# A change to a kernel

A Trainium2 kernel in raw Bass. Each change is traced through the code before it is run; then its result is given, and at the end why.

## The inputs

From the reference program:

~~~python
kernel_name = 'mk_seq_postln_d2_jaxref_r4_781a82'
~~~

The reference program's inputs, by name, type and shape:

~~~text
L0_attn_x: float32 [8, 512, 256]
L0_attn_in_proj_w: float32 [1024, 256]
L0_attn_conv_w: float32 [512, 1, 4]
L0_attn_conv_b: float32 [512]
L0_attn_x_proj_w: float32 [257, 512]
L0_attn_dt_proj_w: float32 [512, 1]
L0_attn_dt_proj_b: float32 [512]
L0_attn_A_log: float32 [1, 128]
L0_attn_norm_w: float32 [512]
L0_attn_out_proj_w: float32 [256, 512]
L0_ffn_w1_w: float32 [1024, 256]
L0_ffn_w1_s: float32 [1024]
L0_ffn_w2_w: float32 [1024, 256]
L0_ffn_w2_s: float32 [1024]
L0_ffn_h1_w: float32 [1024, 1024]
L0_ffn_h1_s: float32 [1024]
L0_ffn_h2_w: float32 [1024, 1024]
L0_ffn_h2_s: float32 [1024]
L0_ffn_w3_w: float32 [256, 1024]
L0_ffn_w3_s: float32 [256]
L1_attn_w_qkv: float32 [768, 256]
L1_attn_w_swiglu: float32 [512, 256]
L1_attn_w_out: float32 [256, 256]
L1_ffn_gate_w: float32 [256, 8]
L1_ffn_fc_w: float32 [8, 256, 1024]
L1_ffn_proj_w: float32 [8, 1024, 256]
~~~

## The kernel

This version passes the check below. Parts that the changes do not touch are left out, as marked.

~~~python
from contextlib import ExitStack
import concourse.bass as bass
from concourse import mybir
import numpy as np
F32 = mybir.dt.float32
BF16 = mybir.dt.bfloat16
U32 = mybir.dt.uint32
ALU = mybir.AluOpType
ACT = mybir.ActivationFunctionType
P = 128
BATCH, SEQ, DIM = 8, 512, 256
INNER = 512
STATE = 128
TAPS = 4
HID = 1024
EXPERTS = 8
TT = SEQ // P
KD = DIM // P
KI = INNER // P
KH = HID // P
PARTS = 3
BLK = 32
BANK = 512
LN_EPS = 1e-5
RMS_EPS = 1.1920929e-07
FIRST = 1
def hold(eng, passed):
    eng.sem_inc(passed, 1)
def project_phase(nc, bank, d):
    with ExitStack() as ctx:
        def sb(name, shape, dt=F32):
            return ctx.enter_context(nc.sbuf_tensor(name, shape, dt))
        counts = []
        def sem(name):
            counts.append(ctx.enter_context(nc.semaphore(name)))
            return counts[-1]
        def dma_sem(name):
            return ctx.enter_context(nc.semaphore(name))
# ... lines 39 to 88 left out
        def _(sp):
            for q in counts:
                sp.sem_inc(q, FIRST)
            for dst, src in ((wx, "wxT"), (wbc, "wbcT"), (cw, "conv_w"), (cb, "conv_b"),
                             (dtw, "dt_w"), (dtb, "dt_b"), (ident, "ident")):
                sp.dma_start(dst[:], d[src]).then_inc(w_in, 16)
            with sp.Fori(0, BATCH // 2) as pair:
                for h in range(2):
                    s = pair * 2 + h
                    for c in range(2):
                        sp.wait_ge(bc_cp, FIRST + s * 2 + c + 1)
                        sp.dma_start(d["BC"][s * 2 + c], bc[:, c]).then_inc(bc_out, 16)
                    for i in range(TT):
                        n = s * TT + i
                        sp.wait_ge(hi_ok, FIRST + n * 2 + 2)
                        sp.wait_ge(mid_ok, FIRST + n * 2 + 2)
                        sp.wait_ge(lo_ok, FIRST + n * 2 + 2)
                        for v in range(2):
                            for c in range(PARTS):
                                sp.dma_start(d["STEP"][v, c, n],
                                             part[:, i % 2, v, c]).then_inc(part_out, 16)
                        if i == 0:
                            sp.wait_ge(bc_out, 16 * 2 * (s + 1))
                            sp.sem_inc(bc_free, 1)
                        sp.wait_ge(part_out, 16 * 2 * PARTS * (n + 1))
                        sp.sem_inc(part_free, 1)
        @block.gpsimd
        def _(pool):
            with pool.Fori(0, BATCH // 2) as pair:
                for h in range(2):
                    s = pair * 2 + h
                    pool.wait_ge(xi_ps, FIRST + s * KI)
                    pool.dma_start(xT[:, h], d["xT"][s]).then_inc(x_in, 16)
        @block.tensor
        def _(pe):
            pe.wait_ge(w_in, 16 * 7)
            with pe.Fori(0, BATCH // 2) as pair:
                for h in range(2):
                    s = pair * 2 + h
                    pe.wait_ge(x_in, 16 * (s + 1))
                    pe.wait_ge(val_ok, FIRST + s * 2 * TT)
                    for e in range(KI):
                        for k in range(KD):
                            mm = pe.matmul(bank[:, e], wx[:, k, e * P:(e + 1) * P], xT[:, h, k],
                                           start=(k == 0), stop=(k == KD - 1))
                        mm.then_inc(xi_ps, 1)
                    pe.wait_ge(xc_ok, FIRST + (s + 1) * KI)
                    pe.wait_ge(bc_cp, FIRST + s * 2)
                    for c in range(2):
                        for k in range(KI):
                            mm = pe.matmul(bank[:, 4 + c], wbc[:, k, 1 + c * STATE:1 + (c + 1) * STATE],
                                           xc[:, k], start=(k == 0), stop=(k == KI - 1))
                        mm.then_inc(bc_ps, 1)
                    pe.wait_ge(r_cp, FIRST + s)
                    for i in range(TT):
                        for k in range(KI):
                            mm = pe.matmul(bank[:, 6, i:i + 1], xc[:, k, i * P:(i + 1) * P], wbc[:, k, 0:1],
                                           start=(k == 0), stop=(k == KI - 1))
                    mm.then_inc(r_ps, 1)
                    pe.wait_ge(xi_cp, FIRST + (s + 1) * KI)
                    for i in range(TT):
                        for k in range(KI):
                            mm = pe.transpose(bank[:, i, k * P:(k + 1) * P], xc[:, k, i * P:(i + 1) * P],
                                              ident[:])
                        mm.then_inc(u_ps, 1)
        @block.scalar
        def _(act):
            with act.Fori(0, BATCH // 2) as pair:
                for h in range(2):
                    s = pair * 2 + h
                    act.wait_ge(pad0, FIRST + 1)
                    act.wait_ge(tap, FIRST + s * KI * TAPS)
                    for e in range(KI):
                        act.wait_ge(xi_ps, FIRST + s * KI + e + 1)
                        act.activation(xpad[:, e, TAPS - 1:], bank[:, e], ACT.Copy).then_inc(xi_cp, 1)
                    act.wait_ge(u_ps, FIRST + s * TT)
                    for e in range(KI):
                        act.wait_ge(tap, FIRST + (s * KI + e + 1) * TAPS)
                        act.activation(xc[:, e], conv[:, e], ACT.Silu).then_inc(xc_ok, 1)
                    act.wait_ge(bc_free, FIRST + s)
                    for c in range(2):
                        act.wait_ge(bc_ps, FIRST + s * 2 + c + 1)
                        act.activation(bc[:, c], bank[:, 4 + c], ACT.Copy).then_inc(bc_cp, 1)
                    for i in range(TT):
                        n, j = s * TT + i, i % 2
                        act.wait_ge(pre_ok, FIRST + n + 1)
                        act.activation(mag[:, j], pre[:, j], ACT.Abs).then_inc(abs_ok, 1)
                        act.wait_ge(abs_ok, FIRST + n + 1)
                        act.activation(mag[:, j], mag[:, j], ACT.Exp, scale=-1.0).then_inc(exp_ok, 1)
                        act.wait_ge(one_ok, FIRST + n + 1)
                        act.activation(lnw[:, j], one[:, j], ACT.Ln).then_inc(ln_ok, 1)
                        act.wait_ge(part_free, FIRST + n)
                        for v in range(2):
                            act.wait_ge(val_ok, FIRST + n * 2 + v + 1)
                            act.activation(part[:, j, v, 0], val[:, j, v], ACT.Copy).then_inc(hi_ok, 1)
                        for v in range(2):
                            act.wait_ge(rest_ok, FIRST + n * 2 + v + 1)
                            act.activation(part[:, j, v, 1], rest[:, j, v], ACT.Copy).then_inc(mid_ok, 1)
        @block.vector
        def _(dve):
            dve.memset(xpad[:, :, 0:TAPS - 1], 0.0).then_inc(pad0, 1)
            dve.wait_ge(w_in, 16 * 7)
            dve.wait_ge(pad0, FIRST + 1)
            with dve.Fori(0, BATCH // 2) as pair:
                for h in range(2):
                    s = pair * 2 + h
                    dve.wait_ge(xc_ok, FIRST + s * KI)
                    for e in range(KI):
                        dve.wait_ge(xi_cp, FIRST + s * KI + e + 1)
                        for t in range(TAPS):
                            at = (s * KI + e) * TAPS + t
                            if t == 0:
                                dve.tensor_scalar(conv[:, e], xpad[:, e, 0:SEQ], cw[:, e, 0:1], cb[:, e:e + 1],
                                                  ALU.mult, ALU.add).then_inc(tap, 1)
                            else:
                                dve.wait_ge(tap, FIRST + at)
                                dve.scalar_tensor_tensor(out=conv[:, e], in0=xpad[:, e, t:t + SEQ],
                                                         scalar=cw[:, e, t:t + 1], in1=conv[:, e],
                                                         op0=ALU.mult, op1=ALU.add).then_inc(tap, 1)
                    dve.wait_ge(r_ps, FIRST + s + 1)
                    dve.tensor_copy(r[:, :], bank[:, 6, 0:TT]).then_inc(r_cp, 1)
                    dve.wait_ge(r_cp, FIRST + s + 1)
                    for i in range(TT):
                        n, j = s * TT + i, i % 2
                        dve.scalar_tensor_tensor(out=pre[:, j], in0=dtw[:], scalar=r[:, i:i + 1], in1=dtb[:],
                                                 op0=ALU.mult, op1=ALU.add).then_inc(pre_ok, 1)
                        dve.wait_ge(exp_ok, FIRST + n + 1)
                        dve.tensor_scalar(one[:, j], mag[:, j], 1.0, None, ALU.add).then_inc(one_ok, 1)
                        dve.wait_ge(one_ok, FIRST + n + 1)
                        dve.wait_ge(ln_ok, FIRST + n + 1)
                        dve.scalar_tensor_tensor(out=mag[:, j], in0=one[:, j], scalar=-1.0, in1=mag[:, j],
                                                 op0=ALU.add, op1=ALU.subtract).then_inc(err_ok, 1)
                        dve.wait_ge(err_ok, FIRST + n + 1)
                        dve.tensor_tensor(lnw[:, j], lnw[:, j], mag[:, j], ALU.subtract).then_inc(log_ok, 1)
                        dve.wait_ge(log_ok, FIRST + n + 1)
                        dve.wait_ge(hi_ok, FIRST + n * 2)
                        dve.scalar_tensor_tensor(out=val[:, j, 0], in0=pre[:, j], scalar=0.0, in1=lnw[:, j],
                                                 op0=ALU.max, op1=ALU.add).then_inc(val_ok, 1)
                        dve.wait_ge(val_ok, FIRST + n * 2 + 1)
                        dve.wait_ge(u_ps, FIRST + n + 1)
                        dve.tensor_tensor(val[:, j, 1], val[:, j, 0], bank[:, i], ALU.mult).then_inc(val_ok, 1)
                        for v in range(2):
                            dve.wait_ge(hi_ok, FIRST + n * 2 + v + 1)
                            dve.wait_ge(val_ok, FIRST + n * 2 + v + 1)
                            dve.tensor_tensor(rest[:, j, v], val[:, j, v], part[:, j, v, 0],
                                              ALU.subtract).then_inc(rest_ok, 1)
                        for v in range(2):
                            dve.wait_ge(mid_ok, FIRST + n * 2 + v + 1)
                            dve.wait_ge(rest_ok, FIRST + n * 2 + v + 1)
                            dve.tensor_tensor(part[:, j, v, 2], rest[:, j, v], part[:, j, v, 1],
                                              ALU.subtract).then_inc(lo_ok, 1)
PAIRS = BATCH // 2
GROUP = 4
ROUND = 2 * BLK
UNITS = 2 * BLK
POOL_COLS = 320
DT_BANKS, V_BANKS = 2, 4
A_SLOTS = 4
H_SLOTS = 2 * 2 * GROUP
CREDIT = 2 * UNITS
def scan_phase(nc, bank, d):
    with ExitStack() as ctx:
        def sb(name, shape, dt=F32):
            return ctx.enter_context(nc.sbuf_tensor(name, shape, dt))
        def sem(name):
            return ctx.enter_context(nc.semaphore(name))
        pick = sb("s_pick", [P, BLK, P], BF16)
        a_log = sb("s_a_log", [P, 1])
        a_neg = sb("s_a_neg", [P, 2])
        step = sb("s_step", [P, 2, 2, 2, INNER], BF16)
        bcol = sb("s_bcol", [P, 2, 2, BLK])
        ccol = sb("s_ccol", [P, 2, 2, BLK])
        cdiag = sb("s_cdiag", [P, 2, 2, GROUP, BLK // GROUP, 32])
        decay = sb("s_decay", [P, A_SLOTS, INNER])
        kept = sb("s_kept", [P, 2, INNER])
        h = sb("s_h", [P, H_SLOTS, INNER])
        y = sb("s_y", [P, 2, INNER])
        w_in = sem("s_w_in")
        zeroed = sem("s_zeroed")
        a_ok = sem("s_a_ok")
        in_blk = [sem("s_in_blk0"), sem("s_in_blk1")]
        diag_ok = sem("s_diag_ok")
        dt_ps = sem("s_dt_ps")
        v_ps = sem("s_v_ps")
        decay_ok = sem("s_decay_ok")
        pool_kept = sem("s_pool_kept")
        dve_kept = sem("s_dve_kept")
        h_ok = sem("s_h_ok")
        h_zero = sem("s_h_zero")
        read_ok = sem("s_read_ok")
        y_cp = sem("s_y_cp")
        y_out = sem("s_y_out")
        passed = sem("s_passed")
        sp_passed = sem("s_sp_passed")
        block = ctx.enter_context(nc.Block())
        DT0, V0, Y0 = 0, DT_BANKS, DT_BANKS + V_BANKS
        def units(pair, it):
            return pair * (SEQ * 2) + it * (ROUND * 2)
        def groups(pair, it):
            return pair * (SEQ * 2 // GROUP) + it * (ROUND * 2 // GROUP)
        def blocks(pair, it):
            return pair * (SEQ // BLK * 2) + it * 4
        @block.sync
        def _(sp):
            sp.dma_start(pick[:], d["pick"]).then_inc(w_in, 16)
            sp.dma_start(a_log[:], d["A_log"]).then_inc(w_in, 16)
            sp.wait_ge(zeroed, 2)
            with sp.Fori(0, PAIRS) as pair:
                with sp.Fori(0, SEQ // ROUND) as it:
                    u0 = units(pair, it)
                    for k in range(2):
                        sp.wait_ge(h_ok, u0 + CREDIT + (k + 1) * UNITS - 2 * UNITS)
                        hold(sp, sp_passed)
                        sp.wait_ge(diag_ok, blocks(pair, it) + CREDIT + 2 * k + 2 - 4)
                        hold(sp, sp_passed)
                        for b in range(2):
                            s = pair * 2 + b
                            t0 = it * 2 + k
                            for v in range(2):
                                for c in range(PARTS):
                                    sp.dma_start(step[c * BLK:(c + 1) * BLK, k, b, v],
                                                 d["STEP_BLK"][v, c, s * (SEQ // BLK) + t0]).then_inc(in_blk[k], 16)
                            for c, dst in ((0, bcol), (1, ccol)):
                                sp.dma_start(dst[:, k, b],
                                             d["BC"][s * 2 + c, :, bass.ds(it * ROUND + k * BLK, BLK)]
                                             ).then_inc(in_blk[k], 16)
        IN_ONE = 2 * (2 * PARTS + 2) * 16
        @block.tensor
        def _(pe):
            pe.sem_inc(read_ok, CREDIT)
            pe.wait_ge(w_in, 32)
            with pe.Fori(0, PAIRS) as pair:
                with pe.Fori(0, SEQ // ROUND) as it:
                    u0, g0 = units(pair, it), groups(pair, it)
                    blk0 = pair * (SEQ // ROUND) + it
                    def read_out(k, g, b):
                        last = k * UNITS + (g * GROUP + GROUP - 1) * 2 + b
                        pe.wait_ge(h_ok, u0 + CREDIT + last + 1)
                        if g == 0:
                            pe.wait_ge(y_cp, blocks(pair, it) + CREDIT + 2 * k + b + 1 - 2)
                        for q in range(GROUP):
                            slot = (2 * (g * GROUP + q) + b) % H_SLOTS
                            mm = pe.matmul(bank[q * 32:(q + 1) * 32, Y0 + b], cdiag[:, k, b, q, g],
                                           h[:, slot], start=(g == 0), stop=(g == BLK // GROUP - 1))
                        mm.then_inc(read_ok, 1)
                    for k in range(2):
                        pe.wait_ge(in_blk[k], (blk0 + 1) * IN_ONE)
                        pe.wait_ge(diag_ok, blocks(pair, it) + CREDIT + 2 * k + 2)
                        for t in range(BLK):
                            for b in range(2):
                                u = k * UNITS + 2 * t + b
                                pe.wait_ge(decay_ok, u0 + CREDIT + u + 1 - DT_BANKS)
                                pe.matmul(bank[:, DT0 + u % DT_BANKS], pick[:, t], step[:, k, b, 0],
                                          start=True, stop=True).then_inc(dt_ps, 1)
                                pe.wait_ge(h_ok, u0 + CREDIT + u + 1 - V_BANKS)
                                pe.matmul(bank[:, V0 + u % V_BANKS], pick[:, t], step[:, k, b, 1],
                                          start=True, stop=True).then_inc(v_ps, 1)
                            g = t // GROUP
                            if t % GROUP == 1 and (k or g):
                                read_out(k if g else 0, g - 1 if g else BLK // GROUP - 1, 0)
                            if t % GROUP == 2 and (k or g):
                                read_out(k if g else 0, g - 1 if g else BLK // GROUP - 1, 1)
                    read_out(1, BLK // GROUP - 1, 0)
                    read_out(1, BLK // GROUP - 1, 1)
        @block.scalar
        def _(act):
            act.sem_inc(decay_ok, CREDIT)
            act.sem_inc(y_cp, CREDIT)
            act.dma_start(a_neg[:, 0:1], d["A_log"]).then_inc(y_out, 16)
            act.wait_ge(y_out, 16)
            act.wait_ge(w_in, 32)
            act.activation(a_neg[:, 0:1], a_log[:], ACT.Exp).then_inc(a_ok, 1)
            act.wait_ge(a_ok, 1)
            act.activation(a_neg[:, 1:2], a_neg[:, 0:1], ACT.Copy, scale=-1.0).then_inc(a_ok, 1)
            act.wait_ge(a_ok, 2)
            with act.Fori(0, PAIRS) as pair:
                with act.Fori(0, SEQ // ROUND) as it:
                    u0, g0 = units(pair, it), groups(pair, it)
                    y0 = blocks(pair, it)
                    def y_copy(k, b):
                        act.wait_ge(read_ok, g0 + CREDIT + (k + 1) * (UNITS // GROUP) - (1 - b))
                        act.wait_ge(y_out, 16 + 16 * GROUP * (y0 + 2 * k + b))
                        act.activation(y[:, b], bank[:, Y0 + b], ACT.Copy).then_inc(y_cp, 1)
                        act.wait_ge(y_cp, y0 + CREDIT + 2 * k + b + 1)
                        s = pair * 2 + b
                        for q in range(GROUP):
                            act.dma_start(d["Y_BLK"][s * (SEQ // BLK) + it * 2 + k, q],
                                          y[q * 32:q * 32 + BLK // GROUP, b]).then_inc(y_out, 16)
                    for u in range(2 * UNITS):
                        act.wait_ge(dt_ps, u0 + u + 1)
                        act.wait_ge(pool_kept, u0 + CREDIT + u + 1 - A_SLOTS)
                        act.wait_ge(dve_kept, u0 + CREDIT + u + 1 - A_SLOTS)
                        act.activation(decay[:, u % A_SLOTS], bank[:, DT0 + u % DT_BANKS], ACT.Exp,
                                       scale=a_neg[:, 1:2]).then_inc(decay_ok, 1)
                        if u == UNITS + 10:
                            y_copy(0, 0)
                        if u == UNITS + 12:
                            y_copy(0, 1)
                    y_copy(1, 0)
                    y_copy(1, 1)
            act.wait_ge(y_out, 16 + 16 * GROUP * BATCH * (SEQ // BLK))
        def kept_waits(eng, pair, u0, u):
            eng.wait_ge(decay_ok, u0 + CREDIT + u + 1)
            eng.wait_ge(h_ok, u0 + CREDIT + u + 1 - 2)
            if u < 2:
                eng.wait_ge(h_zero, (pair + 1) * 2)
        @block.gpsimd
        def _(pool):
            pool.memset(step[:], 0.0).then_inc(zeroed, 1)
            pool.memset(cdiag[:], 0.0).then_inc(zeroed, 1)
            pool.sem_inc(pool_kept, CREDIT)
            pool.sem_inc(diag_ok, CREDIT)
            with pool.Fori(0, PAIRS) as pair:
                with pool.Fori(0, SEQ // ROUND) as it:
                    u0, g0 = units(pair, it), groups(pair, it)
                    blk0 = pair * (SEQ // ROUND) + it
                    def diagonals(k):
                        pool.wait_ge(in_blk[k], (blk0 + 1) * IN_ONE)
                        pool.wait_ge(zeroed, 2)
                        pool.wait_ge(read_ok, g0 + CREDIT + (k + 1) * (UNITS // GROUP) - 2 * (UNITS // GROUP))
                        for b in range(2):
                            flat = cdiag[:, k, b].rearrange("p q c m -> p q (c m)")
                            hold(pool, passed)
                            pool.tensor_copy(flat[:, :, 0:33 * 7 + 1:33],
                                             ccol[:, k, b].rearrange("p (c q) -> p q c", q=GROUP)
                                             ).then_inc(diag_ok, 1)
                    diagonals(0)
                    for u in range(2 * UNITS):
                        if u == UNITS // 2:
                            diagonals(1)
                        kept_waits(pool, pair, u0, u)
                        pool.tensor_tensor(kept[:, u % 2, 0:POOL_COLS], decay[:, u % A_SLOTS, 0:POOL_COLS],
                                           h[:, (u - 2) % H_SLOTS, 0:POOL_COLS], ALU.mult).then_inc(pool_kept, 1)
        @block.vector
        def _(dve):
            dve.sem_inc(dve_kept, CREDIT)
            dve.sem_inc(h_ok, CREDIT)
            with dve.Fori(0, PAIRS) as pair:
                dve.wait_ge(read_ok, pair * (SEQ * 2 // GROUP) + CREDIT)
                for b in range(2):
                    dve.memset(h[:, H_SLOTS - 2 + b], 0.0).then_inc(h_zero, 1)
                with dve.Fori(0, SEQ // ROUND) as it:
                    u0, g0 = units(pair, it), groups(pair, it)
                    blk0 = pair * (SEQ // ROUND) + it
                    for u in range(2 * UNITS):
                        k, t, b = u // UNITS, u % UNITS // 2, u % 2
                        kept_waits(dve, pair, u0, u)
                        dve.tensor_tensor(kept[:, b, POOL_COLS:], decay[:, u % A_SLOTS, POOL_COLS:],
                                          h[:, (u - 2) % H_SLOTS, POOL_COLS:], ALU.mult).then_inc(dve_kept, 1)
                        dve.wait_ge(pool_kept, u0 + CREDIT + u + 1)
                        dve.wait_ge(dve_kept, u0 + CREDIT + u + 1)
                        dve.wait_ge(v_ps, u0 + u + 1)
                        if u % (2 * GROUP) == b:
                            dve.wait_ge(read_ok, g0 + CREDIT + u // (2 * GROUP) * 2 + b + 1 - 4)
                        if u % UNITS == 0:
                            dve.wait_ge(in_blk[k], (blk0 + 1) * IN_ONE)
                        dve.scalar_tensor_tensor(out=h[:, u % H_SLOTS], in0=bank[:, V0 + u % V_BANKS],
                                                 scalar=bcol[:, k, b, t:t + 1], in1=kept[:, b],
                                                 op0=ALU.mult, op1=ALU.add).then_inc(h_ok, 1)
def mix_phase(nc, bank, d, out):
    with ExitStack() as ctx:
        def sb(name, shape, dt=F32):
            return ctx.enter_context(nc.sbuf_tensor(name, shape, dt))
        def sem(name):
            return ctx.enter_context(nc.semaphore(name))
# ... lines 454 to 480 left out
        def S(name):
            if name not in sems:
                sems[name] = sem("m_" + name)
            return sems[name]
        DMA_SEMS = "w_in y_in x_in xT_in fc_in pj_in out_dma".split()
# ... lines 486 to 493 left out
        NW = len(names)
        @block.sync
        def _(sp):
            for name, q in sems.items():
                if name not in DMA_SEMS:
                    sp.sem_inc(q, FIRST)
            for k in names:
                sp.dma_start(w[k][:], d[k]).then_inc(S("w_in"), 16)
            with sp.Fori(0, BATCH) as s:
                sp.wait_ge(S("fc_ok"), FIRST + s * EXPERTS * KH)
                hold(sp, S("sp_passed"))
                sp.wait_ge(S("pj_ps"), FIRST + s * EXPERTS * TT)
                hold(sp, S("sp_passed"))
                sp.dma_start(yt, d["Y_TILES"][s]).then_inc(S("y_in"), 16)
                sp.wait_ge(S("out_ok"), FIRST + s)
                hold(sp, S("sp_passed"))
                sp.dma_start(x[:], d["x_tiles"][s]).then_inc(S("x_in"), 16)
                for e in range(EXPERTS):
                    sp.wait_ge(S("fc_ps"), FIRST + (s * EXPERTS + e) * KH + 2 * KH - 2 * KH)
                    hold(sp, S("sp_passed"))
                    sp.dma_start(fc[:, e % 2], d["fc"][e]).then_inc(S("fc_in"), 16)
                    sp.wait_ge(S("pj_ps"), FIRST + (s * EXPERTS + e) * TT)
                    hold(sp, S("sp_passed"))
                    sp.dma_start(pj[:, e % 2], d["pj"][e]).then_inc(S("pj_in"), 16)
                sp.wait_ge(S("lnx"), FIRST + (s + 1) * 4 * TT)
                hold(sp, S("sp_passed"))
                sp.dma_start(out[s], xn[:]).then_inc(S("out_dma"), 16)
                sp.wait_ge(S("out_dma"), 16 * (s + 1))
                sp.sem_inc(S("out_ok"), 1)
        @block.gpsimd
        def _(pool):
            pool.memset(eps_ln, LN_EPS).then_inc(S("const_ok"), 1)
            pool.memset(eps_rms, RMS_EPS).then_inc(S("const_ok"), 1)
            with pool.Fori(0, BATCH) as s:
                pool.wait_ge(S("z_ps"), FIRST + s * TT)
                pool.dma_start(xT[:], d["xT"][s]).then_inc(S("xT_in"), 16)
        @block.tensor
        def _(pe):
            pe.wait_ge(S("w_in"), 16 * NW)
            def product(dst, lhs, rhs, n):
                for k in range(n):
                    mm = pe.matmul(dst, lhs(k), rhs(k), start=(k == 0), stop=(k == n - 1))
                return mm
            def turn(s, which, src_sem, src_n, first_bank, free):
                for i in range(TT):
                    pe.wait_ge(src_sem, FIRST + src_n + i + 1)
                    if i == 0:
                        for f, n in free:
                            pe.wait_ge(f, FIRST + n)
                    for k in range(KD):
                        mm = pe.transpose(bank[:, first_bank + k, i * P:(i + 1) * P],
                                          xn[:, i, k * P:(k + 1) * P], w["ident"][:])
                mm.then_inc(S(which), 1)
            with pe.Fori(0, BATCH) as s:
                pe.wait_ge(S("xT_in"), 16 * (s + 1))
# ... lines 549 to 552 left out
                for i in range(TT):
                    pe.wait_ge(S("g_ok"), FIRST + s * TT + i + 1)
                    for k in range(KI):
                        mm = pe.transpose(bank[:, 4 + i, k * P:(k + 1) * P], yt[:, i, k * P:(k + 1) * P],
                                          w["ident"][:])
                    mm.then_inc(S("gT_ps"), 1)
                for i in range(TT):
                    pe.wait_ge(S("gT_ok"), FIRST + s * TT + i + 1)
# ... lines 561 to 605 left out
                for c in range(2 * KD):
                    for i in range(TT):
                        mm = pe.transpose(bank[:, c, i * P:(i + 1) * P], ha[:, i, c * P:(c + 1) * P], w["ident"][:])
                    mm.then_inc(S("qkT_ps"), 1)
                pe.wait_ge(S("yc_ok"), FIRST + (s + 1) * KD)
                for f in range(2 * KD):
# ... lines 612 to 620 left out
                for i in range(TT):
                    mm = product(bank[:, 4, i * EXPERTS:(i + 1) * EXPERTS], lambda k: cT[:, k, i * P:(i + 1) * P],
                                 lambda k: w["gate"][:, k], KD)
                mm.then_inc(S("lg_ps"), 1)
                def up(e):
                    pe.wait_ge(S("fc_in"), 16 * (s * EXPERTS + e + 1))
                    for j in range(KH):
                        n = (s * EXPERTS + e) * KH + j
                        if e or j >= 4:
                            pe.wait_ge(S("fc_ok"), FIRST + n - 3)
                        product(bank[:, j % 4], lambda k: fc[:, e % 2, k, j * P:(j + 1) * P], lambda k: cT[:, k], KD
                                ).then_inc(S("fc_ps"), 1)
                def down(e):
                    hid = (ha, hb)[e % 2]
                    pe.wait_ge(S("pj_in"), 16 * (s * EXPERTS + e + 1))
                    pe.wait_ge(S("fc_ok"), FIRST + (s * EXPERTS + e + 1) * KH)
                    for i in range(TT):
                        if e:
                            pe.wait_ge(S("acc"), FIRST + (s * (EXPERTS - 1) + e - 1) * TT + i + 1)
                        elif i == 0:
                            pe.wait_ge(S("gw_ok"), FIRST + (s + 1) * TT)
                        product(bank[:, 4 + i, 0:DIM], lambda k: hid[:, k, i * P:(i + 1) * P],
                                lambda k: pj[:, e % 2, k], KH).then_inc(S("pj_ps"), 1)
# ... lines 644 to 649 left out
        def _(act):
            act.wait_ge(S("w_in"), 16 * NW)
            act.wait_ge(S("const_ok"), FIRST + 2)
            def inverse_root(dst, src, scale, eps, ln_sem, ok_sem, n):
                act.activation(dst, src, ACT.Ln, bias=eps, scale=scale).then_inc(ln_sem, 1)
                act.wait_ge(ln_sem, FIRST + n + 1)
                act.activation(dst, dst, ACT.Exp, scale=-0.5).then_inc(ok_sem, 1)
            def norm(s, m):
                act.wait_ge(S("mv_ok"), FIRST + (s * 4 + m + 1) * TT)
                inverse_root(sm[:, 0:TT], mv[:, :, 1], 1.0, eps_ln, S("ln_l"), S("ln_ok"), s * 4 + m)
            with act.Fori(0, BATCH) as s:
# ... lines 661 to 676 left out
                act.wait_ge(S("xt_ps"), FIRST + 2 * s + 1)
                act.activation(cT[:, 0], bank[:, 4], ACT.Copy).then_inc(S("xt_a"), 1)
                for j in range(KH):
                    act.wait_ge(S("gate_ps"), FIRST + s * KH + j + 1)
# ... lines 681 to 699 left out
                act.wait_ge(S("xnT_ps"), FIRST + s + 1)
                act.activation(cT[:, 0], bank[:, 0], ACT.Copy).then_inc(S("xnT_a"), 1)
                for i in range(TT):
                    act.wait_ge(S("qk_ps"), FIRST + s * TT + i + 1)
# ... lines 704 to 717 left out
                act.wait_ge(S("xt_ps"), FIRST + 2 * s + 2)
                act.activation(cT[:, 0], bank[:, 0], ACT.Copy).then_inc(S("xt_a"), 1)
                act.wait_ge(S("nmx_ok"), FIRST + s + 1)
                for i in range(TT):
# ... lines 722 to 734 left out
        def _(dve):
            dve.wait_ge(S("w_in"), 16 * NW)
            def norm(s, m, src):
# ... lines 738 to 747 left out
                for i in range(TT):
                    dve.tensor_scalar(xn[:, i], src[:, i], mv[:, i, 0:1], sm[:, i:i + 1],
                                      ALU.subtract, ALU.mult).then_inc(S("lnx"), 1)
            with dve.Fori(0, BATCH) as s:
                for i in range(TT):
                    dve.wait_ge(S("rs_ok"), FIRST + s + 1)
                    dve.wait_ge(S("z_ok"), FIRST + s * TT + i + 1)
                    dve.scalar_tensor_tensor(out=yt[:, i], in0=yt[:, i], scalar=sm[:, 12 + i:13 + i], in1=sz[:, i],
                                             op0=ALU.mult, op1=ALU.mult).then_inc(S("g1"), 1)
                for i in range(TT):
                    dve.wait_ge(S("g1"), FIRST + s * TT + i + 1)
                    dve.tensor_tensor(yt[:, i], yt[:, i], w["norm_w"][:], ALU.mult).then_inc(S("g_ok"), 1)
                dve.wait_ge(S("x_in"), 16 * (s + 1))
                for i in range(TT):
# ... lines 762 to 767 left out
                for j in range(KH):
                    dve.wait_ge(S("silu_ok"), FIRST + s * KH + j + 1)
                    dve.wait_ge(S("up_ps"), FIRST + s * KH + j + 1)
                    dve.scalar_tensor_tensor(out=ha[:, j], in0=bank[:, 2 + j % 2], scalar=w["s2"][:, j:j + 1],
                                             in1=hb[:, j], op0=ALU.mult, op1=ALU.mult).then_inc(S("hid_ok"), 1)
                for i in range(TT):
                    dve.wait_ge(S("w3_ps"), FIRST + s * TT + i + 1)
                    dve.tensor_tensor(x[:, i], bank[:, 4 + i, 0:DIM], w["s3"][:], ALU.mult).then_inc(S("w3_s"), 1)
                for i in range(TT):
                    dve.wait_ge(S("w3_s"), FIRST + s * TT + i + 1)
# ... lines 778 to 794 left out
                for c in range(KD):
# ... lines 796 to 798 left out
                    kv, cw, ckv, one = hb[:, 4 + c], ha[:, 4 + c], ha[:, 6 + c], hb[:, 6 + c]
                    dve.tensor_tensor(kv, hb[:, c], bank[:, 4 + c], ALU.mult).then_inc(S("kv_ok"), 1)
                    dve.memset(one, 1.0).then_inc(S("one_ok"), 1)
                    dve.wait_ge(S("one_ok"), FIRST + n)
                    dve.tensor_tensor_scan(cw, one, hb[:, c], 0.0, ALU.mult, ALU.add).then_inc(S("cw_ok"), 1)
                    dve.wait_ge(S("kv_ok"), FIRST + n)
                    dve.tensor_tensor_scan(ckv, one, kv, 0.0, ALU.mult, ALU.add).then_inc(S("ckv_ok"), 1)
                    dve.wait_ge(S("cw_ok"), FIRST + n)
                    dve.tensor_scalar(cw, cw, 1e-6, None, ALU.add).then_inc(S("d1_ok"), 1)
                    dve.wait_ge(S("d1_ok"), FIRST + n)
                    dve.wait_ge(S("eq_ok"), FIRST + n)
                    dve.scalar_tensor_tensor(out=cw, in0=hb[:, 2 + c], scalar=1.0, in1=cw, op0=ALU.add,
                                             op1=ALU.mult).then_inc(S("den_ok"), 1)
                    dve.wait_ge(S("den_ok"), FIRST + n)
                    dve.reciprocal(cw, cw).then_inc(S("rec_ok"), 1)
                    dve.wait_ge(S("rec_ok"), FIRST + n)
                    dve.wait_ge(S("ckv_ok"), FIRST + n)
                    dve.tensor_tensor(one, ckv, cw, ALU.mult).then_inc(S("yc_ok"), 1)
                for c in range(KD):
                    dve.wait_ge(S("sg_ok"), FIRST + s * KD + c + 1)
# ... lines 819 to 869 left out
def block_kernel(nc, d, out):
    with ExitStack() as ctx:
        bank = ctx.enter_context(nc.psum_tensor("bank", [P, 8, BANK], F32))
        step = nc.dram_tensor("step_parts", (2 * PARTS * BATCH * SEQ, INNER), BF16, kind="Internal").ap()
        bcm = nc.dram_tensor("b_and_c", (BATCH * 2 * STATE, SEQ), F32, kind="Internal").ap()
        y = nc.dram_tensor("y_scan", (BATCH * SEQ, INNER), F32, kind="Internal").ap()
# ... lines 876 to 884 left out
def kernel(**inputs):
# ... lines 886 to 888 left out
    def tall(a):
        return a.reshape(a.shape[0] // P, P, -1).transpose(1, 0, 2)
    def row(a):
        return np.broadcast_to(a.reshape(1, -1), (P, a.size))
    def col(a):
        return a.reshape(-1, P).T
# ... lines 895 to 922 left out
    for k, a in arrays.items():
        a = np.ascontiguousarray(a)
        feed[f"in_{k}"] = a
        d[k] = nc.dram_tensor(f"in_{k}", a.shape, mybir.dt.from_np(a.dtype), kind="ExternalInput").ap()
    out = nc.dram_tensor("out", (BATCH, P, TT, DIM), F32, kind="ExternalOutput").ap()
# ... lines 928 to 931 left out
~~~

## The check

Each version is built for the chip and then run in the instruction-level simulator with its race detector on. The run must end, and the outputs must be finite and agree with the reference within bounds. A version can fail by a data race, a semaphore race, a deadlock, NaN or inf, wrong values, a read of memory that it has not written, or a refusal by the build. The simulator fills memory that was never written with NaN and refuses most reads of bytes that still belong to an earlier tile.

## Change 1, to the kernel above

~~~diff
--- before.py
+++ after.py
@@ -237,15 +237,19 @@
                             dve.wait_ge(rest_ok, FIRST + n * 2 + v + 1)
                             dve.tensor_tensor(part[:, j, v, 2], rest[:, j, v], part[:, j, v, 1],
                                               ALU.subtract).then_inc(lo_ok, 1)
-PAIRS = BATCH // 2
+LANES = 4
+TEAMS = BATCH // LANES
 GROUP = 4
-ROUND = 2 * BLK
-UNITS = 2 * BLK
-POOL_COLS = 320
-DT_BANKS, V_BANKS = 2, 4
-A_SLOTS = 4
-H_SLOTS = 2 * 2 * GROUP
-CREDIT = 2 * UNITS
+CHUNKS = BLK // GROUP
+UNITS = LANES * BLK
+READS = LANES * CHUNKS
+HALVES = 2
+TURNS = SEQ // (HALVES * BLK)
+POOL_COLS = 352
+DT_BANKS, V_BANKS, Y_BANKS = 2, 4, LANES // 2
+A_SLOTS = 6
+H_SLOTS = 2 * LANES * GROUP
+CREDIT = HALVES * UNITS
 def scan_phase(nc, bank, d):
     with ExitStack() as ctx:
         def sb(name, shape, dt=F32):
@@ -255,18 +259,18 @@
         pick = sb("s_pick", [P, BLK, P], BF16)
         a_log = sb("s_a_log", [P, 1])
         a_neg = sb("s_a_neg", [P, 2])
-        step = sb("s_step", [P, 2, 2, 2, INNER], BF16)
-        bcol = sb("s_bcol", [P, 2, 2, BLK])
-        ccol = sb("s_ccol", [P, 2, 2, BLK])
-        cdiag = sb("s_cdiag", [P, 2, 2, GROUP, BLK // GROUP, 32])
+        step = sb("s_step", [P, HALVES, LANES, 2, INNER], BF16)
+        bcol = sb("s_bcol", [P, HALVES, LANES, BLK])
+        ccol = sb("s_ccol", [P, HALVES, LANES, BLK])
+        cdiag = sb("s_cdiag", [P, HALVES, LANES, GROUP, CHUNKS, 32])
         decay = sb("s_decay", [P, A_SLOTS, INNER])
-        kept = sb("s_kept", [P, 2, INNER])
+        kept = sb("s_kept", [P, LANES, INNER])
         h = sb("s_h", [P, H_SLOTS, INNER])
-        y = sb("s_y", [P, 2, INNER])
+        y = sb("s_y", [P, Y_BANKS, INNER])
         w_in = sem("s_w_in")
         zeroed = sem("s_zeroed")
         a_ok = sem("s_a_ok")
-        in_blk = [sem("s_in_blk0"), sem("s_in_blk1")]
+        in_blk = [sem(f"s_in_blk{k}") for k in range(HALVES)]
         diag_ok = sem("s_diag_ok")
         dt_ps = sem("s_dt_ps")
         v_ps = sem("s_v_ps")
@@ -282,74 +286,69 @@
         sp_passed = sem("s_sp_passed")
         block = ctx.enter_context(nc.Block())
         DT0, V0, Y0 = 0, DT_BANKS, DT_BANKS + V_BANKS
-        def units(pair, it):
-            return pair * (SEQ * 2) + it * (ROUND * 2)
-        def groups(pair, it):
-            return pair * (SEQ * 2 // GROUP) + it * (ROUND * 2 // GROUP)
-        def blocks(pair, it):
-            return pair * (SEQ // BLK * 2) + it * 4
+        IN_ONE = LANES * (2 * PARTS + 2) * 16
+        def turns(team, it):
+            return team * TURNS + it
         @block.sync
         def _(sp):
             sp.dma_start(pick[:], d["pick"]).then_inc(w_in, 16)
             sp.dma_start(a_log[:], d["A_log"]).then_inc(w_in, 16)
             sp.wait_ge(zeroed, 2)
-            with sp.Fori(0, PAIRS) as pair:
-                with sp.Fori(0, SEQ // ROUND) as it:
-                    u0 = units(pair, it)
-                    for k in range(2):
-                        sp.wait_ge(h_ok, u0 + CREDIT + (k + 1) * UNITS - 2 * UNITS)
+            with sp.Fori(0, TEAMS) as team:
+                with sp.Fori(0, TURNS) as it:
+                    n = turns(team, it)
+                    for k in range(HALVES):
+                        sp.wait_ge(h_ok, n * (HALVES * UNITS) + CREDIT + (k + 1 - HALVES) * UNITS)
                         hold(sp, sp_passed)
-                        sp.wait_ge(diag_ok, blocks(pair, it) + CREDIT + 2 * k + 2 - 4)
+                        sp.wait_ge(diag_ok, n * (HALVES * LANES) + CREDIT + (k + 1 - HALVES) * LANES)
                         hold(sp, sp_passed)
-                        for b in range(2):
-                            s = pair * 2 + b
-                            t0 = it * 2 + k
+                        for b in range(LANES):
+                            s = team * LANES + b
                             for v in range(2):
                                 for c in range(PARTS):
                                     sp.dma_start(step[c * BLK:(c + 1) * BLK, k, b, v],
-                                                 d["STEP_BLK"][v, c, s * (SEQ // BLK) + t0]).then_inc(in_blk[k], 16)
+                                                 d["STEP_BLK"][v, c, s * (SEQ // BLK) + it * HALVES + k]
+                                                 ).then_inc(in_blk[k], 16)
                             for c, dst in ((0, bcol), (1, ccol)):
                                 sp.dma_start(dst[:, k, b],
-                                             d["BC"][s * 2 + c, :, bass.ds(it * ROUND + k * BLK, BLK)]
+                                             d["BC"][s * 2 + c, :, bass.ds((it * HALVES + k) * BLK, BLK)]
                                              ).then_inc(in_blk[k], 16)
-        IN_ONE = 2 * (2 * PARTS + 2) * 16
         @block.tensor
         def _(pe):
             pe.sem_inc(read_ok, CREDIT)
             pe.wait_ge(w_in, 32)
-            with pe.Fori(0, PAIRS) as pair:
-                with pe.Fori(0, SEQ // ROUND) as it:
-                    u0, g0 = units(pair, it), groups(pair, it)
-                    blk0 = pair * (SEQ // ROUND) + it
-                    def read_out(k, g, b):
-                        last = k * UNITS + (g * GROUP + GROUP - 1) * 2 + b
-                        pe.wait_ge(h_ok, u0 + CREDIT + last + 1)
-                        if g == 0:
-                            pe.wait_ge(y_cp, blocks(pair, it) + CREDIT + 2 * k + b + 1 - 2)
+            with pe.Fori(0, TEAMS) as team:
+                with pe.Fori(0, TURNS) as it:
+                    n = turns(team, it)
+                    u0 = n * (HALVES * UNITS)
+                    def read_out(g, b):
+                        k, c = g // CHUNKS, g % CHUNKS
+                        pe.wait_ge(h_ok, u0 + CREDIT + (g + 1) * GROUP * LANES - LANES + b + 1)
+                        if c == 0 and b % 2 == 0:
+                            pe.wait_ge(y_cp, (n * HALVES + k) * Y_BANKS + CREDIT + b // 2 + 1 - Y_BANKS)
                         for q in range(GROUP):
-                            slot = (2 * (g * GROUP + q) + b) % H_SLOTS
-                            mm = pe.matmul(bank[q * 32:(q + 1) * 32, Y0 + b], cdiag[:, k, b, q, g],
-                                           h[:, slot], start=(g == 0), stop=(g == BLK // GROUP - 1))
+                            slot = ((g * GROUP + q) * LANES + b) % H_SLOTS
+                            mm = pe.matmul(bank[q * 32:(q + 1) * 32, Y0 + b // 2], cdiag[:, k, b, q, c],
+                                           h[:, slot], start=(c == 0 and b % 2 == 0),
+                                           stop=(c == CHUNKS - 1 and b % 2 == 1))
                         mm.then_inc(read_ok, 1)
-                    for k in range(2):
-                        pe.wait_ge(in_blk[k], (blk0 + 1) * IN_ONE)
-                        pe.wait_ge(diag_ok, blocks(pair, it) + CREDIT + 2 * k + 2)
+                    for k in range(HALVES):
+                        pe.wait_ge(in_blk[k], (n + 1) * IN_ONE)
+                        pe.wait_ge(diag_ok, (n * HALVES + k + 1) * LANES + CREDIT)
                         for t in range(BLK):
-                            for b in range(2):
-                                u = k * UNITS + 2 * t + b
+                            for b in range(LANES):
+                                u = k * UNITS + LANES * t + b
                                 pe.wait_ge(decay_ok, u0 + CREDIT + u + 1 - DT_BANKS)
                                 pe.matmul(bank[:, DT0 + u % DT_BANKS], pick[:, t], step[:, k, b, 0],
                                           start=True, stop=True).then_inc(dt_ps, 1)
                                 pe.wait_ge(h_ok, u0 + CREDIT + u + 1 - V_BANKS)
                                 pe.matmul(bank[:, V0 + u % V_BANKS], pick[:, t], step[:, k, b, 1],
                                           start=True, stop=True).then_inc(v_ps, 1)
-                            g = t // GROUP
-                            if t % GROUP == 1 and (k or g):
-                                read_out(k if g else 0, g - 1 if g else BLK // GROUP - 1, 0)
-                            if t % GROUP == 2 and (k or g):
-                                read_out(k if g else 0, g - 1 if g else BLK // GROUP - 1, 1)
-                    read_out(1, BLK // GROUP - 1, 0)
-                    read_out(1, BLK // GROUP - 1, 1)
+                            g = k * CHUNKS + t // GROUP
+                            if g:
+                                read_out(g - 1, t % GROUP)
+                    for b in range(LANES):
+                        read_out(HALVES * CHUNKS - 1, b)
         @block.scalar
         def _(act):
             act.sem_inc(decay_ok, CREDIT)
@@ -361,87 +360,95 @@
             act.wait_ge(a_ok, 1)
             act.activation(a_neg[:, 1:2], a_neg[:, 0:1], ACT.Copy, scale=-1.0).then_inc(a_ok, 1)
             act.wait_ge(a_ok, 2)
-            with act.Fori(0, PAIRS) as pair:
-                with act.Fori(0, SEQ // ROUND) as it:
-                    u0, g0 = units(pair, it), groups(pair, it)
-                    y0 = blocks(pair, it)
-                    def y_copy(k, b):
-                        act.wait_ge(read_ok, g0 + CREDIT + (k + 1) * (UNITS // GROUP) - (1 - b))
-                        act.wait_ge(y_out, 16 + 16 * GROUP * (y0 + 2 * k + b))
-                        act.activation(y[:, b], bank[:, Y0 + b], ACT.Copy).then_inc(y_cp, 1)
-                        act.wait_ge(y_cp, y0 + CREDIT + 2 * k + b + 1)
-                        s = pair * 2 + b
-                        for q in range(GROUP):
-                            act.dma_start(d["Y_BLK"][s * (SEQ // BLK) + it * 2 + k, q],
-                                          y[q * 32:q * 32 + BLK // GROUP, b]).then_inc(y_out, 16)
-                    for u in range(2 * UNITS):
+            with act.Fori(0, TEAMS) as team:
+                with act.Fori(0, TURNS) as it:
+                    n = turns(team, it)
+                    u0 = n * (HALVES * UNITS)
+                    def y_copy(k, j):
+                        act.wait_ge(read_ok, (n * HALVES + k + 1) * READS + CREDIT - (LANES - 2 * j - 2))
+                        at = (n * HALVES + k) * Y_BANKS + j
+                        act.wait_ge(y_out, 16 + 16 * GROUP * 2 * at)
+                        act.activation(y[:, j], bank[:, Y0 + j], ACT.Copy).then_inc(y_cp, 1)
+                        act.wait_ge(y_cp, at + CREDIT + 1)
+                        for b in range(2 * j, 2 * j + 2):
+                            s = team * LANES + b
+                            for q in range(GROUP):
+                                row = q * 32 + b % 2 * CHUNKS
+                                act.dma_start(d["Y_BLK"][s * (SEQ // BLK) + it * HALVES + k, q],
+                                              y[row:row + CHUNKS, j]).then_inc(y_out, 16)
+                    for u in range(HALVES * UNITS):
                         act.wait_ge(dt_ps, u0 + u + 1)
                         act.wait_ge(pool_kept, u0 + CREDIT + u + 1 - A_SLOTS)
                         act.wait_ge(dve_kept, u0 + CREDIT + u + 1 - A_SLOTS)
                         act.activation(decay[:, u % A_SLOTS], bank[:, DT0 + u % DT_BANKS], ACT.Exp,
                                        scale=a_neg[:, 1:2]).then_inc(decay_ok, 1)
-                        if u == UNITS + 10:
-                            y_copy(0, 0)
-                        if u == UNITS + 12:
-                            y_copy(0, 1)
-                    y_copy(1, 0)
-                    y_copy(1, 1)
+                        k, late = u // UNITS, u % UNITS
+                        if k and late in (12, 19):
+                            y_copy(k - 1, late // 19)
+                    for j in range(Y_BANKS):
+                        y_copy(HALVES - 1, j)
             act.wait_ge(y_out, 16 + 16 * GROUP * BATCH * (SEQ // BLK))
-        def kept_waits(eng, pair, u0, u):
+        def kept_waits(eng, team, u0, u):
             eng.wait_ge(decay_ok, u0 + CREDIT + u + 1)
-            eng.wait_ge(h_ok, u0 + CREDIT + u + 1 - 2)
-            if u < 2:
-                eng.wait_ge(h_zero, (pair + 1) * 2)
+            eng.wait_ge(h_ok, u0 + CREDIT + u + 1 - LANES)
+            if u < LANES:
+                eng.wait_ge(h_zero, (team + 1) * LANES)
         @block.gpsimd
         def _(pool):
             pool.memset(step[:], 0.0).then_inc(zeroed, 1)
             pool.memset(cdiag[:], 0.0).then_inc(zeroed, 1)
             pool.sem_inc(pool_kept, CREDIT)
             pool.sem_inc(diag_ok, CREDIT)
-            with pool.Fori(0, PAIRS) as pair:
-                with pool.Fori(0, SEQ // ROUND) as it:
-                    u0, g0 = units(pair, it), groups(pair, it)
-                    blk0 = pair * (SEQ // ROUND) + it
+            with pool.Fori(0, TEAMS) as team:
+                with pool.Fori(0, TURNS) as it:
+                    n = turns(team, it)
+                    u0 = n * (HALVES * UNITS)
                     def diagonals(k):
-                        pool.wait_ge(in_blk[k], (blk0 + 1) * IN_ONE)
+                        pool.wait_ge(in_blk[k], (n + 1) * IN_ONE)
                         pool.wait_ge(zeroed, 2)
-                        pool.wait_ge(read_ok, g0 + CREDIT + (k + 1) * (UNITS // GROUP) - 2 * (UNITS // GROUP))
-                        for b in range(2):
+                        pool.wait_ge(read_ok, (n * HALVES + k + 1 - HALVES) * READS + CREDIT)
+                        for b in range(LANES):
                             flat = cdiag[:, k, b].rearrange("p q c m -> p q (c m)")
+                            first = b % 2 * CHUNKS
                             hold(pool, passed)
-                            pool.tensor_copy(flat[:, :, 0:33 * 7 + 1:33],
+                            pool.tensor_copy(flat[:, :, first:first + 33 * (CHUNKS - 1) + 1:33],
                                              ccol[:, k, b].rearrange("p (c q) -> p q c", q=GROUP)
                                              ).then_inc(diag_ok, 1)
                     diagonals(0)
-                    for u in range(2 * UNITS):
+                    for u in range(HALVES * UNITS):
                         if u == UNITS // 2:
                             diagonals(1)
-                        kept_waits(pool, pair, u0, u)
-                        pool.tensor_tensor(kept[:, u % 2, 0:POOL_COLS], decay[:, u % A_SLOTS, 0:POOL_COLS],
-                                           h[:, (u - 2) % H_SLOTS, 0:POOL_COLS], ALU.mult).then_inc(pool_kept, 1)
+                        kept_waits(pool, team, u0, u)
+                        pool.tensor_tensor(kept[:, u % LANES, 0:POOL_COLS], decay[:, u % A_SLOTS, 0:POOL_COLS],
+                                           h[:, (u - LANES) % H_SLOTS, 0:POOL_COLS], ALU.mult).then_inc(pool_kept, 1)
         @block.vector
         def _(dve):
             dve.sem_inc(dve_kept, CREDIT)
             dve.sem_inc(h_ok, CREDIT)
-            with dve.Fori(0, PAIRS) as pair:
-                dve.wait_ge(read_ok, pair * (SEQ * 2 // GROUP) + CREDIT)
-                for b in range(2):
-                    dve.memset(h[:, H_SLOTS - 2 + b], 0.0).then_inc(h_zero, 1)
-                with dve.Fori(0, SEQ // ROUND) as it:
-                    u0, g0 = units(pair, it), groups(pair, it)
-                    blk0 = pair * (SEQ // ROUND) + it
-                    for u in range(2 * UNITS):
-                        k, t, b = u // UNITS, u % UNITS // 2, u % 2
-                        kept_waits(dve, pair, u0, u)
-                        dve.tensor_tensor(kept[:, b, POOL_COLS:], decay[:, u % A_SLOTS, POOL_COLS:],
-                                          h[:, (u - 2) % H_SLOTS, POOL_COLS:], ALU.mult).then_inc(dve_kept, 1)
+            with dve.Fori(0, TEAMS) as team:
+                dve.wait_ge(read_ok, team * (TURNS * HALVES * READS) + CREDIT)
+                for b in range(LANES):
+                    dve.memset(h[:, H_SLOTS - LANES + b], 0.0).then_inc(h_zero, 1)
+                with dve.Fori(0, TURNS) as it:
+                    n = turns(team, it)
+                    u0 = n * (HALVES * UNITS)
+                    def keep(u):
+                        kept_waits(dve, team, u0, u)
+                        dve.tensor_tensor(kept[:, u % LANES, POOL_COLS:], decay[:, u % A_SLOTS, POOL_COLS:],
+                                          h[:, (u - LANES) % H_SLOTS, POOL_COLS:], ALU.mult).then_inc(dve_kept, 1)
+                    keep(0)
+                    for u in range(HALVES * UNITS):
+                        k, t, b = u // UNITS, u % UNITS // LANES, u % LANES
+                        if u + 1 < HALVES * UNITS:
+                            keep(u + 1)
                         dve.wait_ge(pool_kept, u0 + CREDIT + u + 1)
                         dve.wait_ge(dve_kept, u0 + CREDIT + u + 1)
                         dve.wait_ge(v_ps, u0 + u + 1)
-                        if u % (2 * GROUP) == b:
-                            dve.wait_ge(read_ok, g0 + CREDIT + u // (2 * GROUP) * 2 + b + 1 - 4)
+                        if u % (GROUP * LANES) == b:
+                            dve.wait_ge(read_ok, n * (HALVES * READS) + CREDIT
+                                        + (u // (GROUP * LANES) - 2) * LANES + b + 1)
                         if u % UNITS == 0:
-                            dve.wait_ge(in_blk[k], (blk0 + 1) * IN_ONE)
+                            dve.wait_ge(in_blk[k], (n + 1) * IN_ONE)
                         dve.scalar_tensor_tensor(out=h[:, u % H_SLOTS], in0=bank[:, V0 + u % V_BANKS],
                                                  scalar=bcol[:, k, b, t:t + 1], in1=kept[:, b],
                                                  op0=ALU.mult, op1=ALU.add).then_inc(h_ok, 1)
~~~

### Trace

1. Hunks in order.
   - Constants: `LANES` 4, `TEAMS` 2, `CHUNKS` 8, `UNITS` 128, `READS` 32, `HALVES` 2, `TURNS` 8, `POOL_COLS` 352, `Y_BANKS` 2, `A_SLOTS` 6, `H_SLOTS` 32, `CREDIT` 256.
   - Buffers: `step`, `bcol`, `ccol`, `cdiag` and `kept` gain lanes; `decay` and `h` gain slots; `y` is `[P, 2, INNER]`.
   - SP: input DMAs per half for four lanes; waits on `h_ok` and `diag_ok`; increments `in_blk[k]`.
   - PE: four lanes per step; `read_out(g, b)` puts two lanes in one Y bank; new start/stop flags and `y_cp` wait.
   - ACT: `y_copy(k, j)` copies a bank and stores two lanes; it is called at late 12 and 19 and at the end of the turn.
   - Pool: `diagonals` writes at offset `first`; `kept` is indexed by `u % LANES`.
   - DVE: `keep(u + 1)` is issued ahead of the update of u; new `read_ok` wait; four memsets per team.

2. Space. Per partition: `pick` 8192, `step` 16384, `bcol` and `ccol` 2048, `cdiag` 32768, `decay` 12288, `kept` 8192, `h` 65536, `y` 4096, small tensors 12. The total is 149516 bytes, far below about 208 KiB. PSUM: DT banks 0-1, V banks 2-5, Y banks 6-7, which makes eight.

3. SP inputs. DMAs per half are 4 × (6 + 2) = 32, so 512 increments, equal to `IN_ONE`. For turn n and k=0 the wait is `h_ok` ≥ 256n + 256 − 128, which is the end of half 0 of turn n−1, the last user of `step[:, 0]` and `bcol[:, 0]`. For k=1 it is 256n + 256, the end of half 1. `diag_ok` ≥ 8n + 256 − 4 for k=0 covers the four `ccol` copies of the previous half 0. Can `in_blk[k]` be raised while an older wait is open? PE and DVE passed theirs before the last `h_ok` of that half, and Pool passed its own before `diag_ok`. No.

4. Diagonals. The flat index is `first + 33c` = 32c + (c + first), with first 0 or 8, so column c + first ≤ 15 of 32. The slice ends at 8 + 231 + 1 = 240 of 256. Even lanes fill rows 0-7 of each quadrant and odd lanes rows 8-15. All other entries stay zero from `pool.memset(cdiag[:], 0.0)`, and Pool waits `zeroed` ≥ 2. The rewrite guard `(n * HALVES + k + 1 - HALVES) * READS + CREDIT` gives 64n − 32 + 256 for k=0 and 64n + 256 for k=1: the previous turn's reads of that half. It holds.

5. Does sharing a Y bank break accumulation? For c=0, b=0 each of the four quadrants gets `start=True`. Per the Trainium skill's PSUM page, `first_mm` clears bits of the bank in the written quadrants only, so the four quadrants are independent. Lane 1, c=0 has start False and finds the bits set by lane 0, so it adds. Lane 1's zero columns add 0 × finite h to rows 0-7, and lane 0 does the same to rows 8-15. The sums are right. The last write, c=7 with b odd, carries stop. Lanes 2 and 3 do the same in bank 7.

6. Bank hand-over. For half k, `read_ok` after lane 1 of chunk 7 is 32(2n + k + 1) + 256 − 2, equal to the wait for j=0; j=1 waits with 0 subtracted. PE's next start on bank 6+j waits `y_cp` ≥ 2(2n+k) + 256 + j − 1, which is the previous half's copy j. Lane 1 has no wait, but lane 0 precedes it on PE, where matmuls run in program order. No reader meets a writer.

7. Y output. At copy `at`, 8·at DMAs were issued before, and the wait is 16 + 128·at, so every one has landed before `y[:, j]` is overwritten. The final wait is 16 + 16·4·8·16 = 8208; issued: 2·8·2·2·8 = 512 DMAs, 8192 + 16. Row `q * 32 + b % 2 * CHUNKS` matches step 4, and the shape is still 8 rows.

8. `h` ring. Unit u overwrites u−32. At u%16 = b (0..3) DVE waits `read_ok` ≥ 64n + 256 + (u//16 − 2)·4 + b + 1, the reading of that lane in the group two back. One `read_out` reads all four steps of the lane, so later u of the group are covered. For u=16 the value is 64n + 256 − 3, the previous turn's group 15, lane 0. PE reads slot `((g*4+q)*4+b) % 32`, the same as u%32, and 256 is a multiple of 32. The `h_ok` wait for g=0, b=0 is u0 + 256 + 13, unit 12 = step 3, lane 0. Correct.

9. DVE lookahead. `keep(u+1)` waits `h_ok` ≥ u0 + 256 + u − 2, so units through u−3 are done. Unit u−3 both produced the h it reads and was the last reader of kept slot (u+1)%4. The update of u waits `dve_kept` and `pool_kept` at u+1; an extra `keep(u+1)` on the same FIFO engine cannot finish first. Pool's kept columns 0:352 and DVE's 352:512 meet exactly.

10. Does `decay[:, u % A_SLOTS]` wrap wrongly? 256 % 6 = 4. Units 252-255 of a turn use slots 0-3, and unit 0 of the next turn uses slot 0 again, only four units later. ACT's wait `u0 + CREDIT + 1 - A_SLOTS` covers only unit 250. Alone, this would race with the reads of unit 252.
   Before that activation, though, ACT runs `y_copy(1, 1)`, which waits `read_ok` ≥ 32(2n+2) + 256. That needs PE's `read_out(15, 3)`, which waits `h_ok` ≥ u0 + 256 + 256. DVE raised that after `pool_kept` and `dve_kept` reached unit 255. All decay readers are finished, and the suspicion closes. Producer and consumers use the same u inside a turn. The other moduli, 2, 4 and 32, divide 256.

11. Deadlock at the lookahead. The update of 16g−4+b, needed by `read_out(g-1, b)` at t=4g+b, needs decay 16g−3+b; PE has already issued dt through 16g+4b+3. At the turn's end u=255 has no lookahead. dt u needs decay u−2 and v u needs h u−4, both reachable.

12. Deadlock at ACT's pauses. At u=140 ACT waits for lane 1 of group 7, read by PE at t=1 of half 1 (units to 135 issued). That needs h 125 and so decay 126, already done. At u=147 it needs lane 3, issued at t=3, requiring h 127 and decay 128. PE's `read_out(8, 0)` at t=4 needs `y_copy(0, 0)`, which ran at 140; `read_out(8, 2)` at t=6 needs copy 1 at 147, whose dt was issued at t=4. No cycle.

13. Team change. Memsets go to slots 28-31, which units 0-3 read as (u−4)%32. DVE first waits `read_ok` ≥ 512·team + 256, all reads of the former team, which implies all Pool work. `h_zero` ≥ 4(team+1) gates units 0-3 on both engines, including `keep(0)` to `keep(3)`.

14. Operands. The update has one PSUM input; Pool touches SBUF only; outputs start at partitions 0, 32, 64, 96; each output is one 512-column fp32 bank. The printed code no longer uses `PAIRS` or `ROUND`. `block_kernel` is partly left out, so its names are not judged.

15. Weighing. No fault was met. The riskiest access is ACT's write to `decay` slot 0 at a new turn, closed by the `read_ok` wait in `y_copy(HALVES - 1, 1)`. Next is two lanes accumulating in one Y bank, closed by `start=(c == 0 and b % 2 == 0)`. The forecast is a pass.

Verdict before the run: it passes the check (chance of passing: 88 in 100).

### Result

The version passed the check.

## Why change 1 passed

A near version deadlocked:

~~~text
DeadlockException: Deadlock detected!
simulate(): machine quiescent with 21 timeline(s) still parked — deadlock:
  Core 0: ACT waits for PE, PE waits for ACT.
  The program has branches, so an instruction said to be still to come may never run.
  Core 0: ACT is stuck at I-5029 (RegisterAlu, just before kernel.py:383): s_dt_ps (Sem134) is 148 and must be >= 149. PE I-1925 (Matmult, kernel.py:342) adds 1 on each pass of its loop, and PE is stuck in that loop at I-2996; 255 more instructions would add to it.
[cut]
~~~

From that version to this one:

~~~diff
--- before.py
+++ after.py
@@ -384,6 +384,6 @@
                                        scale=a_neg[:, 1:2]).then_inc(decay_ok, 1)
                         k, late = u // UNITS, u % UNITS
-                        if k and late in (24, 28):
-                            y_copy(k - 1, (late - 24) // 4)
+                        if k and late in (12, 19):
+                            y_copy(k - 1, late // 19)
                     for j in range(Y_BANKS):
                         y_copy(HALVES - 1, j)
~~~

The tightest place is where ACT pauses for `y_copy` in half 1. After the dt matmuls of t=4 (units 144-147), PE enters `read_out(8, 0)`. With n=0 it waits for `y_cp` ≥ 257, the first Y copy. The dt of unit 148 comes only at t=5, so `y_copy(0, 0)` must run after unit 147 at the latest. By the same count, `read_out(8, 2)` at t=6 needs the second copy by unit 155.

The near version placed the copies after units 152 and 156. Its message says `s_dt_ps` is 148 and must be >= 149: ACT waits for unit 148's dt while PE waits for ACT. That PE's stop at I-2996 is this `y_cp` wait is likely, because the message prints no semaphore for it.

`if k and late in (12, 19)` puts the copies after units 140 and 147, with `late // 19` giving 0 and 1. They are not too early either. PE reaches `read_out(7, 1)` after issuing units to 135, which needs decay 133, and `read_out(7, 3)` after units to 143, which needs decay 141. ACT has issued both by then.

The deciding rule comes from the code: each engine's block issues in order, so a copy must precede the first activation whose dt lies behind the wait for that copy.

On a chip. No chip run of this version is shown, and a pass in the simulator leaves that open.

The trace in hindsight. The forecast was right. Step 12 decided it: it places `read_out(8, 0)` at t=4 and `read_out(8, 2)` at t=6, after copies at 140 and 147.
Step 12 understates two needs. "needs h 125 and so decay 126": getting PE through unit 135 needs h 131 and decay 133. "requiring h 127 and decay 128": getting through unit 143 needs h 139 and decay 141. All are met before units 140 and 147, so its conclusion stands.
Step 15 ranks the `decay` wrap as riskiest, although the nearby failure is the copy placement. The pass agrees with steps 5, 10 and 11 on the shared Y bank, the slot wrap and the lookahead. `block_kernel` stayed unjudged.

To carry over. When an engine's side task is placed at a fixed point in its unrolled loop, compute the latest unit at which its consumer still feeds that loop and the earliest at which its inputs can exist, counting everything issued ahead on the other engine.
